# A change to a kernel

A Trainium2 kernel in raw Bass. Each change is traced through the code before it is run; then its result is given, and at the end why.

## The inputs

From the reference program:

~~~python
kernel_name = 'mk_macaron_d4_jaxref_r8_4f9ed2'
~~~

The reference program's inputs, by name, type and shape:

~~~text
L0_attn_x: float32 [4, 256, 256]
L0_attn_w_qkv: float32 [256, 768]
L0_attn_w_out: float32 [256, 256]
L0_attn_ln_scale: float32 [16]
L0_attn_ln_bias: float32 [16]
L0_ffn_lut: float32 [16]
L0_ffn_gate_idx: int32 [688, 256]
L0_ffn_up_idx: int32 [688, 256]
L0_ffn_down_idx: int32 [256, 688]
L1_attn_freqs: float32 [256, 32, 2]
L1_attn_wq_w: float32 [2048, 256]
L1_attn_wq_b: float32 [2048]
L1_attn_wkv_a_w: float32 [64, 256]
L1_attn_wkv_b_w: float32 [4096, 64]
L1_attn_norm_w: float32 [64]
L1_attn_out_w: float32 [256, 2048]
L1_attn_out_b: float32 [256]
L1_ffn_W_router: float32 [256, 8]
L1_ffn_We_gate: float32 [8, 256, 176]
L1_ffn_We_up: float32 [8, 256, 176]
L1_ffn_We_down: float32 [8, 176, 256]
L1_ffn_Ws_gate: float32 [256, 352]
L1_ffn_Ws_up: float32 [256, 352]
L1_ffn_Ws_down: float32 [352, 256]
L2_attn_Wq: float32 [256, 2048]
L2_attn_Wk: float32 [256, 2048]
L2_attn_Wv: float32 [256, 2048]
L2_attn_Wa: float32 [256, 16]
L2_attn_ba: float32 [16]
L2_attn_Wb: float32 [256, 16]
L2_attn_bb: float32 [16]
L2_attn_Wg: float32 [256, 2048]
L2_attn_Wo: float32 [2048, 256]
L2_attn_qcw: float32 [2048, 4]
L2_attn_qcb: float32 [2048]
L2_attn_kcw: float32 [2048, 4]
L2_attn_kcb: float32 [2048]
L2_attn_vcw: float32 [2048, 4]
L2_attn_vcb: float32 [2048]
L2_attn_ln_w: float32 [128]
L2_attn_ln_b: float32 [128]
L2_ffn_gate_w: float32 [64, 256]
L2_ffn_gate_up_proj: float32 [64, 256, 192]
L2_ffn_down_proj: float32 [64, 96, 256]
L2_ffn_shared_gate_w: float32 [192, 256]
L2_ffn_shared_up_w: float32 [192, 256]
L2_ffn_shared_down_w: float32 [256, 192]
L3_attn_wq: float32 [256, 256]
L3_attn_wk: float32 [256, 64]
L3_attn_wv: float32 [256, 64]
L3_attn_wo: float32 [256, 256]
L3_attn_wiq: float32 [256, 16]
L3_attn_wik: float32 [256, 16]
L3_attn_cwa: float32 [16]
L3_attn_cwb: float32 [16]
L3_ffn_w_up_q: int32 [1024, 256]
L3_ffn_w_up_scale: float32 [1024, 4]
L3_ffn_b_up: float32 [1024]
L3_ffn_w_up_lora_a: float32 [256, 16]
L3_ffn_w_up_lora_b: float32 [16, 1024]
L3_ffn_w_down_q: int32 [256, 1024]
L3_ffn_w_down_scale: float32 [256, 16]
L3_ffn_b_down: float32 [256]
L3_ffn_w_down_lora_a: float32 [1024, 16]
L3_ffn_w_down_lora_b: float32 [16, 256]
~~~

## The kernel

This version passes the check below. Parts that the changes do not touch are left out, as marked.

~~~python
import math
from contextlib import ExitStack
import concourse.bass as bass
from concourse import mybir
ALU = mybir.AluOpType
ACT = mybir.ActivationFunctionType
F32 = mybir.dt.float32
I32 = mybir.dt.int32
BF16 = mybir.dt.bfloat16
AX_X = mybir.AxisListType.X
AX_XY = mybir.AxisListType.XY
P = 128
BATCH, SEQ, D = 4, 256, 256
TOKENS = BATCH * SEQ
# ... lines 15 to 19 left out
LARGEST = 3e38
# ... lines 21 to 25 left out
class Stage:
# ... lines 27 to 32 left out
    def sb(self, name, shape, dt=F32):
        return self.ctx.enter_context(self.nc.sbuf_tensor(f"{self.name}_{name}_{self.seen}", shape, dt))
    def ps(self, name, shape, dt=F32):
        return self.ctx.enter_context(self.nc.psum_tensor(f"{self.name}_{name}_{self.seen}", shape, dt))
# ... lines 37 to 52 left out
class Core:
    def __init__(self, nc, ctx):
        def sb(name, shape, dt=F32):
            return ctx.enter_context(nc.sbuf_tensor(name, shape, dt))
# ... lines 57 to 61 left out
        self.before = sb("before", [P, P])
        self.upto = sb("upto", [P, P])
        self.after = sb("after", [P, P])
# ... lines 65 to 74 left out
    def clear_rows(self, sp, rows):
        for n in range(2):
            flat = rows[n].rearrange("(p r) d -> p (r d)", p=P)
# ... lines 78 to 85 left out
def start_stage(nc, core, x_in):
    with Stage(nc, "start") as st:
# ... lines 88 to 91 left out
        def _(sp):
            for q, x_loaded in enumerate(core.x_loaded):
# ... lines 94 to 116 left out
def norm_stage(nc, core, kept=None, prefetch=None, x_loaded=None):
    with Stage(nc, "norm") as st:
# ... lines 119 to 155 left out
        def _(act):
            act.wait_ge(mean_var_done, TILES)
            act.activation(sd[:], mean_var[:, :, 1], ACT.Sqrt, bias=core.norm_eps[:]).then_inc(sd_done, 1)
            for h in range(HALVES):
                act.wait_ge(turned, KC * per_half * (h + 1))
                act.copy(core.xnT[:, 0, h * HALF:(h + 1) * HALF], turn[:, 0, h, :])
# ... lines 162 to 176 left out
def l0_ffn_stage(nc, core, name, w):
    with Stage(nc, name) as st:
# ... lines 179 to 193 left out
        def _(pe):
# ... lines 195 to 205 left out
            def down(u):
                for h in range(HALVES):
                    pe.wait_ge(hidden_ready, 2 * u + h + 1)
                    rows = min(F0, INTER0 - u * F0)
                    for c in range(KC):
                        mm = pe.matmul(ps_down[c][h][:], w[0:rows, u, IN0 + c * P:IN0 + (c + 1) * P],
                                       hidden[u % 2][0:rows, h * HALF:(h + 1) * HALF],
# ... lines 213 to 221 left out
            for q, bank in enumerate(turn_banks):
# ... lines 223 to 231 left out
        def _(act):
# ... lines 233 to 238 left out
            for h in range(HALVES):
                act.wait_ge(down_done, UNITS0 + h)
                act.copy(sums[:, 0, h * HALF:(h + 1) * HALF], ps_down[0][h][:]).then_inc(sums_ready[0], 1)
        @block.vector
        def _(dve):
# ... lines 244 to 255 left out
            for q, bank in enumerate(turn_banks):
# ... lines 257 to 276 left out
def l0_decode_ffn_stage(nc, core, name, w, lut, in_idx, out_idx, idle=None):
# ... lines 278 to 285 left out
    with Stage(nc, name) as st:
# ... lines 287 to 320 left out
        def columns(v):
            return slice(v % 2 * PART, (v % 2 + 1) * PART)
        def leaf_of(v, k):
            return w[:, v // 2, columns(v)] if k == ROOT else leaf[k - (k > ROOT)][:]
        def mask(bit):
# ... lines 326 to 347 left out
        def _(pe):
            def up(u, h):
# ... lines 350 to 352 left out
                for g, bank in enumerate(banks(u, h)):
# ... lines 354 to 358 left out
            def down(u, h):
                rows = rows_of(u)
                pe.wait_ge(hidden_ready, 2 * u + h + 1)
                for c in range(KC):
                    mm = pe.matmul(ps_down[c][h][:], w[0:rows, u, IN0 + c * P:IN0 + (c + 1) * P],
                                   hidden[u % 2][0:rows, h * HALF:(h + 1) * HALF],
# ... lines 365 to 373 left out
            for q, bank in enumerate(turn_banks):
# ... lines 375 to 383 left out
        def _(act):
# ... lines 385 to 403 left out
            def make_mask(v, bit):
                if bit == OUTER:
# ... lines 406 to 408 left out
                    act.activation(mask(bit), fold[1][:], ACT.Relu, bias=above_outer, scale=-1.0)\
                        .then_inc(mask_ready[bit], 1)
                elif bit == HIGH:
# ... lines 412 to 414 left out
                    act.activation(mask(bit), fold[0][:], ACT.Relu, bias=above_high, scale=-1.0)\
                        .then_inc(mask_ready[bit], 1)
                else:
                    act.wait_ge(joined, joined_by(v, OUTER))
                    act.activation(mask(bit), idx[:, v // 2, columns(v)], ACT.Relu, bias=above_tall)\
# ... lines 420 to 446 left out
            for h in range(HALVES):
                act.wait_ge(down_done, 2 * (UNITS0 - 1) + h + 1)
                act.copy(sums[:, 0, h * HALF:(h + 1) * HALF], ps_down[0][h][:]).then_inc(sums_ready[0], 1)
        @block.vector
        def _(dve):
# ... lines 452 to 461 left out
            def join(v, wanted):
                for n, (bit, into, taken) in enumerate(JOINS):
# ... lines 464 to 468 left out
                    else:
                        made = [m for m, (_, x, _) in enumerate(JOINS[:n]) if x in (into, taken)]
                        dve.wait_ge(joined, len(JOINS) * v + max(made) + 1)
                    dve.copy_predicated(leaf_of(v, into), mask(bit).bitcast(I32), leaf_of(v, taken)).then_inc(joined, 1)
# ... lines 473 to 499 left out
            for q, bank in enumerate(turn_banks):
# ... lines 501 to 506 left out
class AttentionWeights:
    def __init__(self, nc, ctx, name, columns):
        def sb(tensor, shape):
            return ctx.enter_context(nc.sbuf_tensor(f"{name}_{tensor}", shape, F32))
# ... lines 511 to 519 left out
class Asked:
    def __init__(self, nc, ctx, name, shapes):
        self.at = [ctx.enter_context(nc.sbuf_tensor(f"{name}_{tensor}", shape, F32)) for tensor, shape in shapes]
# ... lines 523 to 527 left out
def rope_qkv_stage(nc, core, name, held, heads, qk, v_cols, v_view):
    N = heads * HEAD
    with Stage(nc, name) as st:
# ... lines 531 to 548 left out
        def _(pe):
            pe.wait_ge(loaded, 32)
            for t in range(TILES):
# ... lines 552 to 554 left out
                for bank, lo, hi in ((ps_qk[t % 2], 0, N), (ps_v[t % 2], N, N + v_cols)):
                    for c in range(KC):
                        mm = pe.matmul(bank[:, 0:hi - lo], core.xnT[:, c, t * P:(t + 1) * P], w[:, c, lo:hi],
# ... lines 558 to 560 left out
        def _(act):
            for t in range(TILES):
# ... lines 563 to 566 left out
                act.copy(raw[t % 2][:], ps_qk[t % 2][:, 0:N]).then_inc(raw_ready, 1)
                width = v_view(t).shape[-1]
                act.copy(v_view(t), ps_v[t % 2][:, 0:v_cols].rearrange("p (h d) -> p h d", d=width))\
# ... lines 570 to 601 left out
def turn_stage(nc, core, name, src, chunks, dst, affine=None):
    with Stage(nc, name) as st:
# ... lines 604 to 618 left out
        def _(act):
            if affine is not None:
                act.wait_ge(affine.loaded, affine.all)
            for t in range(0, TILES, 2):
                act.wait_ge(turned, t + 1)
                out, bank = dst[:, :, t * P:(t + 1) * P], banks[t % 4][:, 0:chunks, :]
                if affine is None:
                    act.copy(out, bank).then_inc(copied[0], 1)
# ... lines 627 to 641 left out
def project_stage(nc, core, name, oT, held):
    with Stage(nc, name) as st:
# ... lines 644 to 648 left out
        def _(pe):
            pe.wait_ge(loaded, 16)
            for t in range(TILES):
                for c in range(KC):
                    mm = pe.matmul(banks[t // 2][:, t % 2, :], oT[:, c, t * P:(t + 1) * P], w[:, c, :],
# ... lines 654 to 661 left out
def l0_head_norm_stage(nc, core, qk, wt, folded):
# ... lines 663 to 665 left out
    with Stage(nc, "head_norm") as st:
# ... lines 667 to 680 left out
        wk_g = st.sb("wk_g", [P, HEADS1, LATENT])
# ... lines 682 to 692 left out
        def _(pool):
# ... lines 694 to 703 left out
            pool.tensor_tensor(wk_g[:], wt.wk[:], metric[:, 0, :].unsqueeze(2).broadcast_to([P, HEADS1, LATENT]),
                               ALU.mult).then_inc(wk_ready, 1)
        @block.tensor
        def _(pe):
            def fold_out(g):
# ... lines 709 to 711 left out
                for i in range(2):
                    for e in range(2):
                        h = 2 * (2 * g + i) + e
                        mm = pe.matmul(bank[e * LATENT:(e + 1) * LATENT, i * D:(i + 1) * D], wt.wv[:, h, :],
# ... lines 716 to 722 left out
            for g in range(4):
                for i in range(2):
                    p = 2 * g + i
                    for c in range(KC):
                        for e in range(2):
                            h = 2 * p + e
                            at = (i * KC + c) * P + e * LATENT
                            mm = pe.matmul(fold_q[g][:, at:at + LATENT], wt.wq[:, h, c * P:(c + 1) * P],
# ... lines 731 to 762 left out
        def _(act):
            def keep_q(g):
                act.wait_ge(q_folded, g + 1)
                act.copy(folded.q_fold[:, 2 * g:2 * g + 2].rearrange("p a c n -> p (a c n)"), fold_q[g][:])\
                    .then_inc(q_taken, 1)
            def keep_o(g):
                act.wait_ge(o_folded, g + 1)
                act.copy(folded.o_fold[:, 2 * g:2 * g + 2].rearrange("p a n -> p (a n)"),
# ... lines 771 to 785 left out
            for e in range(2):
                rows = slice(e * LATENT, (e + 1) * LATENT)
                act.copy(folded.q_bias[rows, :], ps_bias[rows, :, e])
            keep_o(3)
def l0_attention(nc, core, held, asked, wt, folded):
# ... lines 791 to 793 left out
    with ExitStack() as ctx:
        def sb(name, shape):
            return ctx.enter_context(nc.sbuf_tensor(f"l0a_{name}", shape, F32))
        v1 = sb("v1", [P, TILES, HEADS, WIDE])
        qkT = sb("qkT", [P, 2 * KC, TOKENS])
        with nc.sbuf_tensor("l0a_qk", [P, TILES, 2 * D], F32) as qk:
# ... lines 800 to 804 left out
        with Stage(nc, "l0_heads") as st:
            own = asked.at[1]
            own_k = [st.sb(f"own_k{i}", [P, ROWS, TOKENS]) for i in range(2)]
            NB = 3
# ... lines 809 to 811 left out
            raw = [st.sb(f"raw{i}", [P, SEQ]) for i in range(2)]
            inverse = [st.sb(f"inverse{i}", [P, 2, ROWS]) for i in range(2)]
            ps_s = [st.ps(f"ps_s{i}", [P, 2, HALF]) for i in range(NB)]
            ps_o = st.ps("ps_o", [P, HALF])
# ... lines 816 to 818 left out
            scored = st.sem("scored")
# ... lines 820 to 827 left out
            PAIRS = BATCH * HEADS // 2
            QUADS = PAIRS // 2
            block = st.block()
            def place(n):
                return n // 8, n // 2 % BATCH, (2 * (n % 2), 2 * (n % 2) + 1)
# ... lines 833 to 844 left out
            def _(pe):
                def scores(n):
                    group, b, heads = place(n)
                    for i, j in enumerate(heads):
# ... lines 849 to 851 left out
                        q = qkT[:, group // 2, b * SEQ:(b + 1) * SEQ]
                        k = own_k[group % 2][:, j, b * SEQ:(b + 1) * SEQ]
                        pe.matmul(ps_s[n % NB][:, i, 0:2 * P], k[:, 0:P], q, start=True, stop=True)
                        mm = pe.matmul(ps_s[n % NB][:, i, 2 * P:3 * P], k[:, P:2 * P], q[:, P:2 * P],
                                       start=True, stop=True)
                    mm.then_inc(scored, 1)
                def values(m):
# ... lines 859 to 862 left out
                    for k in range(2):
                        for j in range(ROWS):
                            mm = pe.matmul(ps_o[WIDE * j:WIDE * (j + 1), k * P:2 * P],
# ... lines 866 to 886 left out
            def _(act):
                def take(m):
# ... lines 889 to 891 left out
                    act.copy(raw[m % 2][:], ps_o[:, 0:SEQ]).then_inc(raw_ready, 1)
                for n in range(PAIRS + 4):
                    if n < PAIRS:
                        act.wait_ge(scored, n + 1)
                        if n >= NB:
                            act.wait_ge(fourth_ready, n - NB + 1)
                        act.activation(squares[n % NB][:].rearrange("p i k n -> p i (k n)"),
                                       ps_s[n % NB][:, :, 0:3 * P], ACT.Square).then_inc(squared, 1)
# ... lines 900 to 902 left out
            def _(dve):
# ... lines 904 to 918 left out
                def keep_own(group, j):
                    if group >= 2 and j == 0:
                        dve.wait_ge(scored, 8 * (group - 1))
# ... lines 922 to 940 left out
        oT = sb("oT", [P, KC, TOKENS])
        turn_stage(nc, core, "l0_turn_o", o, KC, oT)
        project_stage(nc, core, "l0_project", oT, held)
class Held:
    def __init__(self, nc, ctx, name, t, layer, experts, units, f):
        def sb(tensor, shape):
            return ctx.enter_context(nc.sbuf_tensor(f"{name}_{tensor}", shape, F32))
# ... lines 948 to 965 left out
def l1_experts_stage(nc, core, name, t, xn, rows, results, held, idle):
    E = EXPERTS1
    PADS = 8 - TOP1
# ... lines 969 to 973 left out
    with Stage(nc, name) as st:
        logit = st.sb("logit", [P, TILES, E + PADS])
# ... lines 976 to 1059 left out
        def _(sp):
# ... lines 1061 to 1063 left out
            for n, chunk in enumerate(chunks):
                sp.dma_start(xs[:, chunk.start:chunk.stop, :],
                             rows[chunk.start * P:chunk.stop * P].rearrange("(i p) d -> p i d", p=P))\
# ... lines 1067 to 1074 left out
        def _(pool):
            pool.memset(logit[:, :, E:], LARGEST).then_inc(padded, 1)
# ... lines 1077 to 1085 left out
            for k, source in enumerate((xn, xn_second)):
# ... lines 1087 to 1090 left out
            for k, source in enumerate((xn, xn_second)):
                pool.wait_ge(row_ready, k + 1)
                for i in range(TILES):
                    pool.indirect_dma_start(
                        rows[:, :], bass.IndirectOffsetOnAxis(row_at[:, k, i:i + 1], 0), source[:, i, :], None)\
# ... lines 1096 to 1104 left out
        def _(pe):
            def shared(s):
# ... lines 1107 to 1109 left out
                for j, bank in enumerate(shared_banks[s % 2]):
# ... lines 1111 to 1114 left out
            def shared_out_of(n):
# ... lines 1116 to 1118 left out
                for r in range(2):
                    at = slice((2 * n + r) * P, (2 * n + r + 1) * P)
# ... lines 1121 to 1198 left out
        def _(act):
            act.activation(spare[:], core.half_col[:], ACT.Exp).then_inc(table_ready, 1)
            for i in range(0, TILES, TILES // 2):
                act.copy(xn_second[:, i:i + TILES // 2, 0:D], xn[:, i:i + TILES // 2, 0:D]).then_inc(copied, 1)
            act.wait_ge(shifted, 1)
            act.activation(prob[:], prob[:], ACT.Exp).then_inc(exp_ready, 1)
            for s in range(SHARED):
                h, u = s // UNITS1, s % UNITS1
                for j, (kept, func) in enumerate(((shared_gate, ACT.Silu), (shared_up, ACT.Copy))):
# ... lines 1208 to 1210 left out
            for i in range(SORTED1 + 1):
# ... lines 1212 to 1216 left out
                if i >= 1:
# ... lines 1218 to 1220 left out
                    act.copy(hiddenT[(i - 1) % 2][:], bank_h[0:PART1, 0:2 * P].rearrange("p (j s) -> p j s", j=2))\
                        .then_inc(h_ready, 1)
        @block.vector
        def _(dve):
# ... lines 1225 to 1233 left out
            step(dve.tensor_copy(logit[:, :, 0:E], logits))
            settled()
            dve.wait_ge(padded, 1)
            for i in range(TILES):
                step(dve.max(best[:, i, :], logit[:, i, :]))
            settled()
            for i in range(TILES):
                step(dve.match_replace(marked[:, i, :], best[:, i, :], logit[:, i, :], -LARGEST))
            dve.tensor_tensor(prob[:], logit[:, :, 0:E], across(best[:, :, PADS]), ALU.subtract).then_inc(shifted, 1)
            settled()
            dve.tensor_scalar(chosen[:], marked[:, :, 0:E], -LARGEST, None, ALU.is_equal).then_inc(chosen_ready, 1)
# ... lines 1245 to 1279 left out
            for s in range(SHARED):
                h, u = s // UNITS1, s % UNITS1
                at = slice(h * HALF, (h + 1) * HALF)
# ... lines 1283 to 1303 left out
            def take_x(i):
# ... lines 1305 to 1309 left out
                if i % CHUNK == 0:
                    chunk = chunks[i // CHUNK]
                    at = slice(chunk.start, chunk.stop)
# ... lines 1313 to 1337 left out
LATENT = 64
# ... lines 1339 to 1342 left out
class L1Folded:
    def __init__(self, nc, ctx):
        def sb(name, shape):
            return ctx.enter_context(nc.sbuf_tensor(f"l1f_{name}", shape, F32))
        self.wa = sb("wa", [P, KC, LATENT])
        self.gain = sb("gain", [P, LATENT])
# ... lines 1349 to 1355 left out
class L1Weights:
    def __init__(self, nc, ctx):
        def sb(name, shape):
            return ctx.enter_context(nc.sbuf_tensor(f"l1w_{name}", shape, F32))
        self.columns = sb("columns", [P, 3, HEADS1])
        self.wk = sb("wk", [P, HEADS1, LATENT])
        self.wq = sb("wq", [P, HEADS1, D])
        self.wv = sb("wv", [P, HEADS1, LATENT])
# ... lines 1364 to 1373 left out
def l1_latent_stage(nc, core, wt, lat, latT):
    with Stage(nc, "latent") as st:
        eps = st.sb("eps", [P, 1])
        squares = st.sb("squares", [P, TILES, LATENT])
        plain = st.sb("plain", [P, TILES, LATENT])
# ... lines 1379 to 1381 left out
        ps = st.ps("ps", [P, TILES, LATENT])
# ... lines 1383 to 1394 left out
        def _(pool):
            pool.memset(eps[:], RMS_EPS).then_inc(eps_ready, 1)
            pool.memset(latT[:, 0, :], 0.0).then_inc(cleared, 1)
            pool.memset(latT[:, 1, :], 0.0).then_inc(cleared, 1)
# ... lines 1399 to 1413 left out
        def _(act):
# ... lines 1415 to 1418 left out
            act.activation(rms[:], total[:], ACT.Sqrt, bias=eps[:], scale=1.0 / LATENT).then_inc(rms_ready, 1)
            act.wait_ge(turned, 2)
            act.wait_ge(cleared, 2)
            for e in range(2):
                rows = slice(e * LATENT, (e + 1) * LATENT)
                act.copy(latT[rows, e, HALF:], turn[rows, 1, :])
        @block.vector
        def _(dve):
# ... lines 1427 to 1431 left out
            dve.tensor_tensor(plain[:], ps[:], inverse[:].unsqueeze(2).broadcast_to([P, TILES, LATENT]),
# ... lines 1433 to 1435 left out
            gain = wt.gain[:].unsqueeze(1).broadcast_to([P, TILES, LATENT])
# ... lines 1437 to 1441 left out
            for e in range(2):
                rows = slice(e * LATENT, (e + 1) * LATENT)
                dve.tensor_copy(latT[rows, e, 0:HALF], turn[rows, 0, :])
class WideProject:
    PARTS = 4
    def __init__(self, nc, weights):
        self.weights = weights
        self.per = weights.shape[0] // self.PARTS
        self.loaded = [nc.alloc_semaphore(f"wide_loaded{i}") for i in range(self.PARTS)]
# ... lines 1451 to 1453 left out
def wide_project_stage(nc, core, name, oT, project, early, heads, l3):
    w_up, w_down, up_q, up_scale, up_a, up_b, down_q, down_scale, down_a, down_b = l3
    with Stage(nc, name) as st:
# ... lines 1457 to 1497 left out
        def _(pe):
            def add_heads(t, some):
                for h in some:
                    mm = pe.matmul(banks[t % 4][:, t // 4, :], oT[:, h, t * P:(t + 1) * P], parts[h // per][:, h % per, :],
# ... lines 1502 to 1552 left out
def pair_project_stage(nc, core, name, oT, w, bias, pairs):
    with Stage(nc, name) as st:
        row = st.sb("row", [P, D])
# ... lines 1556 to 1564 left out
        def _(pe):
            for t in range(TILES):
                for p in range(pairs):
                    mm = pe.matmul(banks[t // 2][:, t % 2, :], oT[:, p, t * P:(t + 1) * P], w[:, p, :],
# ... lines 1569 to 1572 left out
            dve.wait_ge(bias_loaded, 16)
            dve.tensor_tensor(core.x[:], core.x[:], row[:].unsqueeze(1).broadcast_to([P, TILES, D]),
                              ALU.add).then_inc(bias_added, 1)
            dve.wait_ge(bias_added, 1)
            for q in range(4):
                dve.wait_ge(projected, 2 * q + 2)
                dve.tensor_tensor(core.x[:, 2 * q:2 * q + 2, :], core.x[:, 2 * q:2 * q + 2, :],
                                  banks[q][:], ALU.add)
# ... lines 1581 to 1587 stand in the diff
        lat = sb("lat", [P, TILES, 2, LATENT])
        latT = sb("latT", [P, 2, TOKENS])
        q_fold, q_bias, o_fold = wt.q_fold, wt.q_bias, wt.o_fold
        oT = sb("oT", [P, PAIRS1, TOKENS])
        l1_latent_stage(nc, core, wt, lat, latT)
        with Stage(nc, "l1_heads") as st:
            qT = [st.sb(f"qT{b}", [P, TOKENS]) for b in range(2)]
            mask = st.sb("mask", [P, 2 * P])
            logit = [st.sb(f"logit{i}", [P, 3 * P]) for i in range(4)]
            shift = st.sb("shift", [P, 4, 2])
            total = st.sb("total", [P, 4, 4])
            inverse = st.sb("inverse", [P, 2, 4])
            e = [st.sb(f"e{i}", [P, 3 * P]) for i in range(NE)]
            eT = [st.sb(f"eT{i}", [P, 3 * P]) for i in range(4)]
# ... lines 1602 to 1608 stand in the diff
            q_ready = st.sem("q_ready")
            scored = st.sem("scored")
            shift_ready = st.sem("shift_ready")
            exp_done = st.sem("exp_done")
            turned = st.sem("turned")
            eT_ready = st.sem("eT_ready")
            summed = st.sem("summed")
            inverse_ready = st.sem("inverse_ready")
            scaled = st.sem("scaled")
# ... lines 1618 to 1625 stand in the diff
            @block.sync
            def _(sp):
                idle(sp)
            @block.gpsimd
            def _(pool):
                pool.memset(mask[:], 0.0).then_inc(mask_step, 1)
                pool.wait_ge(mask_step, 1)
                pool.affine_select(out=mask[:, P:], in_=mask[:, P:], compare_op=ALU.is_ge, fill=MASKED, base=0,
                                   pattern=[[-1, P]], channel_multiplier=1).then_inc(mask_ready, 1)
                for m in range(2 * UNITS):
# ... lines 1636 to 1638 left out
                    for j, (lo, hi) in enumerate(PARTS):
                        at = 2 * j + i
                        pool.tensor_scalar(e[m % NE][:, lo:hi], e[m % NE][:, lo:hi], inverse[:, n % 2, at:at + 1], None,
                                           ALU.mult).then_inc(scaled, 1)
            @block.tensor
            def _(pe):
                def project(j):
                    if j > 0:
                        pe.wait_ge(q_ready, j)
                    for c in range(KC):
                        mm = pe.matmul(ps_q[:], q_fold[:, j // 2, c, :],
                                       core.xnT[:, c, (j % 2) * HALF:(j % 2 + 1) * HALF],
                                       start=(c == 0), stop=(c == KC - 1))
                    mm.then_inc(q_done, 1)
# ... lines 1653 to 1664 stand in the diff
                        pe.wait_ge(eT_ready, m - 1)
                    for j in range(3):
                        tr = pe.transpose(ps_t[m % 2][:, j * P:(j + 1) * P], e[m % NE][:, j * P:(j + 1) * P],
                                          core.ident[:])
# ... lines 1669 to 1680 stand in the diff
                            if k == 1:
                                mm.then_inc(summed, 1)
                project(0)
                project(1)
                for n in range(UNITS + 3):
                    if n < UNITS:
                        scores(n)
                    if 2 <= n < UNITS + 2:
                        turn(2 * (n - 2))
                        turn(2 * (n - 2) + 1)
                    if n < UNITS and project_at(n) is not None:
                        project(project_at(n))
                    if n >= 3:
                        values(n - 3)
            @block.scalar
            def _(act):
                def take_q(j):
                    p = j // 2
                    act.wait_ge(q_done, j + 1)
                    if p >= 2:
                        act.wait_ge(scored, 2 * BATCH * (p - 1))
                    act.activation(qT[p % 2][:, (j % 2) * HALF:(j % 2 + 1) * HALF], ps_q[:], ACT.Identity,
# ... lines 1703 to 1709 stand in the diff
                        act.wait_ge(inverse_ready, n - 3)
                    for j, (lo, hi) in enumerate(PARTS):
                        at = 2 * j + m % 2
                        act.activation(e[m % NE][:, lo:hi], logit[m % 4][:, lo:hi], ACT.Exp,
                                       bias=shift[:, m % 4, j:j + 1], scale=-1.0,
                                       accum_out=total[:, n % 4, at:at + 1]).then_inc(exp_done, 1)
# ... lines 1716 to 1722 stand in the diff
                    if n < UNITS:
                        exps(2 * n)
                        exps(2 * n + 1)
                    if n < UNITS and project_at(n) is not None:
                        take_q(project_at(n))
                    if n >= 3:
                        take_o(n - 3)
# ... lines 1730 to 1745 stand in the diff
                    if m >= 4:
                        dve.wait_ge(summed, 2 * (m // 2 - 1))
                    dve.tensor_copy(eT[m % 4][:], ps_t[m % 2][:, 0:3 * P]).then_inc(eT_ready, 1)
                def invert(n):
                    dve.wait_ge(exp_done, 4 * (n + 1))
                    if n >= 2:
                        dve.wait_ge(scaled, 4 * (n - 1))
# ... lines 1753 to 1762 left out
        pair_project_stage(nc, core, "l1_project", oT, o_fold, b_out, PAIRS1)
# ... lines 1764 to 1768 left out
CHUNKS2 = SEQ // P
LOG_BEFORE, LOG_UPTO, B, NEG_B, NEG_BG, TO_END, FROM_START = range(7)
COLUMNS = 7
def l2_decay_stage(nc, core, asked, table, rows_out):
    with Stage(nc, "decay") as st:
        w, row = asked.at
# ... lines 1775 to 1780 left out
        rows = st.sb("rows", [P, P])
        ps = st.ps("ps", [P, TILES, 2 * HEADS2])
# ... lines 1783 to 1800 left out
        def _(sp):
            sp.wait_ge(rows_ready, 1)
            sp.dma_start(rows_out.rearrange("h t p -> (h t) p"), rows[:]).then_inc(stored, 16)
# ... lines 1804 to 1819 left out
        def _(act):
# ... lines 1821 to 1829 left out
            for i, x in enumerate((ps_upto, ps_before, ps_after)):
                act.activation(sums[:, i], x, ACT.Exp).then_inc(exp_ready, 1)
        @block.vector
        def _(dve):
# ... lines 1834 to 1851 left out
            dve.tensor_copy(rows[:], ps_rows).then_inc(rows_ready, 1)
# ... lines 1853 to 1861 left out
def l2_fill_counts():
# ... lines 1863 to 1892 left out
    return {(bank, what, h): n + 1 for bank, uses in order.items() for n, (what, h) in enumerate(uses)}
def l2_heads_stage(nc, core, w_heads, conv_heads, table, rows, affine, first_w, conv, oT, w, spare, project_out):
# ... lines 1895 to 1897 left out
    TOP, LOW = slice(0, WIDE), slice(WIDE, P)
    BLOCKS = [slice(q * BK, (q + 1) * BK) for q in range(P // BK)]
    B0, B1, B2, B3 = BLOCKS
    PAIR = 2 * P + BK
    SY = BATCH
    S = range(SY)
# ... lines 1904 to 1908 left out
    with Stage(nc, "l2_heads") as st:
        row = st.sb("row", [P, BATCH, CHUNKS2, P])
# ... lines 1911 to 1913 left out
        padded = [st.sb(f"padded{i}", [P, BATCH, PAD + SEQ]) for i in range(3)]
        taps = [st.sb(f"taps{i}", [P, BATCH, SEQ]) for i in range(3)]
# ... lines 1916 to 1941 left out
        bank = [[st.ps(f"bank{c}{i}", [P, SY, P]) for i in range(3)] for c in range(2)]
# ... lines 1943 to 1999 left out
        def _(sp):
# ... lines 2001 to 2006 left out
            def load_row(p):
                if p >= 1:
                    sp.wait_ge(gap_ready, 4 * p)
                sp.dma_start(row[:].rearrange("p s c n -> p (s c n)"),
                             rows[p].rearrange("t n -> (t n)").partition_broadcast(P))\
# ... lines 2012 to 2022 left out
        def _(pe):
# ... lines 2024 to 2203 left out
            for t in range(TILES // 2):
                if t % 2 == 0:
                    pe.wait_ge(read[EARLY_BANK[t // 2]], EARLY_READS[t // 2])
                for a in range(4):
                    if a == 0 and t == 0:
                        pe.wait_ge(gated, 4)
                    mm = pe.matmul(early_sum(t), oT[:, a, t * P:(t + 1) * P], first_part[:, a, :],
# ... lines 2211 to 2216 left out
        def _(act):
            def take(p, which, what, half):
# ... lines 2219 to 2223 left out
                src = bank_of.rearrange("p (s n) -> p s n", n=SEQ)
                act.copy(padded[which][:, 2 * half:2 * half + 2, PAD:], src)
# ... lines 2226 to 2252 left out
            def keep_z(c, h):
                act.wait_ge(read[f"b{c}0"], nth[f"b{c}0", "z", h])
                for q, at in ((B0, 0), (B1, BK)):
                    last = act.copy(z[c][q, :, at:at + BK], mz[c][q, :, 1, :])
                last.then_inc(z_ready[c], 1)
            def take_x(c, h):
                name = f"b{c}1"
                act.wait_ge(filled[name], nth[name, "x", h])
                act.copy(Y[c][B2, :, B3], bank[c][1][B2, :, 0:BK]).then_inc(low_ready[c], 1)
                act.copy(z[c][B1, :, 0:BK], bank[c][1][B1, :, 0:BK])
                act.copy(Y[c][B0, :, B1], bank[c][1][B0, :, 0:BK]).then_inc(read[name], 1)
            def take_corner(c, h):
                name = f"b{c}1"
                act.wait_ge(filled[name], nth[name, "corner", h])
                act.copy(Y[c][TOP, :, LOW], bank[c][1][TOP, :, 0:WIDE]).then_inc(read[name], 1)
# ... lines 2268 to 2273 left out
            def whole(name, what, h, dst):
                act.wait_ge(filled[name], nth[name, what, h])
                act.copy(flat(dst[:]), flat(tile_of_bank[name][:])).then_inc(read[name], 1)
# ... lines 2277 to 2342 left out
        def _(dve):
            WHAT = {K: "k", Q: "q", V: "v"}
            def convolve(p, which, j):
# ... lines 2346 to 2351 left out
                dve.scalar_tensor_tensor(out=taps[which][:], in0=padded[which][:, :, j:j + SEQ],
# ... lines 2353 to 2429 left out
            def gate_o(h):
# ... lines 2431 to 2434 left out
                dve.scalar_tensor_tensor(out=oT[:, h, :], in0=gate[h % 2][:], scalar=1.0, in1=shaped[:],
# ... lines 2436 to 2513 left out
            for i, name in enumerate(EARLY_BANK):
# ... lines 2515 to 2568 left out
def l2_attention(nc, core, rows, w_gates, b_gates, w_heads, conv_heads, ln_w, ln_b, w_out, l3):
    with ExitStack() as ctx:
        oT = ctx.enter_context(nc.sbuf_tensor("l2a_oT", [P, HEADS2, TOKENS], F32))
# ... lines 2572 to 2576 left out
        with nc.sbuf_tensor("l2a_table", [P, HEADS2, COLUMNS, TILES], F32) as table:
            with ExitStack() as early:
# ... lines 2579 to 2584 left out
                l2_decay_stage(nc, core, gates, table, rows)
            l2_heads_stage(nc, core, w_heads, conv_heads, table, rows, affine, first_w, conv, oT, w, l3[:2], project)
        wide_project_stage(nc, core, "l2_project", oT, project, w, HEADS2, l3)
def l2_experts_stage(nc, core, name, t, xn, results, cleared, held):
    E, S = EXPERTS2, CAPACITY2
# ... lines 2590 to 2593 left out
    PADS = 8 - TOP2
    UNKNOWN = float(4 * TOKENS)
    BOTH = (slice(0, S), slice(S, P))
    UNITS = HALVES * SHARED2
    with Stage(nc, name) as st:
        logit = st.sb("logit", [P, TILES, E + PADS])
# ... lines 2600 to 2620 left out
        row = st.sb("row", [P, GROUPS, PAIRS])
# ... lines 2622 to 2658 left out
        shift_ready = st.sem("shift_ready")
        exp_done = st.sem("exp_done")
# ... lines 2661 to 2696 left out
        def _(sp):
# ... lines 2698 to 2712 left out
            rows = results.rearrange("(t p k) d -> t p k d", p=P, k=TOP2)
            for i in range(TILES):
                if i >= 2 * SETS:
                    sp.wait_ge(back_added, 2 * TOP2)
                sp.dma_start(back[i % (2 * SETS)], rows[i]).then_inc(back_loaded[i], 16)
        @block.gpsimd
        def _(pool):
            pool.memset(logit[:, :, E:], LARGEST).then_inc(padded, 1)
# ... lines 2721 to 2756 left out
        def _(pe):
# ... lines 2758 to 2766 left out
            def shared_out_of(n):
# ... lines 2768 to 2772 left out
                for r in range(2):
                    at = slice((2 * n + r) * P, (2 * n + r + 1) * P)
# ... lines 2775 to 2889 left out
            for n, i in enumerate(BY_PE):
# ... lines 2891 to 2896 left out
        def _(act):
            act.activation(shift[:, 0:1], core.half_col[:], ACT.Exp).then_inc(table_ready, 1)
            act.wait_ge(shift_ready, 1)
            for i in range(TILES):
                act.activation(prob[:, i, :], logit[:, i, 0:E], ACT.Exp, bias=shift[:, i:i + 1],
                               accum_out=total[:, i:i + 1]).then_inc(exp_done, 1)
            for s in range(UNITS):
                h, u = s // SHARED2, s % SHARED2
                at = slice(h * HALF, (h + 1) * HALF)
# ... lines 2906 to 2909 left out
                act.copy(shared_up[:, u, at], banks[1][0:F2, :]).then_inc(shared_taken, 1)
            def take_x(g):
# ... lines 2912 to 2914 left out
                for c in range(KC):
                    act.copy(xgT[g % 2][:, c, :], bank_x[c][:]).then_inc(x_read, 1)
            take_x(0)
            for g in range(GROUPS):
# ... lines 2919 to 2927 left out
                act.copy(hiddenT[b][:], bank_r[0:F2, :]).then_inc(h_ready, 1)
# ... lines 2929 to 2932 left out
                for i in range(2):
                    act.wait_ge(e_filled, 2 * g + i + 1)
                    act.copy(eo[b][:, 2 * i:2 * i + 2, :], bank_e[i][:]).then_inc(eo_ready, 1)
            act.wait_ge(weights_ready, 1)
            for n, i in enumerate(BY_PE):
# ... lines 2938 to 2941 left out
        def _(dve):
# ... lines 2943 to 2948 left out
            def one_hot(g, q):
# ... lines 2950 to 2953 left out
                for i in range(0, TILES, TILES // pieces):
                    some = slice(i, i + TILES // pieces)
# ... lines 2956 to 2959 left out
            def locate(g, pairs=slice(0, PAIRS)):
# ... lines 2961 to 2990 left out
            for j, half in enumerate(BOTH):
# ... lines 2992 to 2994 left out
            step(dve.tensor_copy(logit[:, :, 0:E], logits))
            settled()
            dve.wait_ge(padded, 1)
            for i in range(TILES):
                step(dve.max(best[:, i, :], logit[:, i, :]))
            settled()
            dve.wait_ge(table_ready, 1)
            dve.tensor_scalar(shift[:], best[:, :, PADS], -1.0, None, ALU.mult).then_inc(shift_ready, 1)
            for i in range(TILES):
                step(dve.match_replace(marked[:, i, :], best[:, i, :], logit[:, i, :], -LARGEST))
            settled()
            dve.tensor_scalar(chosen[:], marked[:, :, 0:E], -LARGEST, None, ALU.is_equal).then_inc(chosen_ready, 1)
# ... lines 3007 to 3018 left out
            locate(0, slice(0, 1))
            one_hot(0, 2)
            locate(0, slice(1, 2))
            one_hot(0, 3)
            locate(0, slice(2, 3))
            one_hot(1, 0)
            locate(0, slice(3, 4))
# ... lines 3026 to 3038 left out
            for g in range(GROUPS):
# ... lines 3040 to 3050 left out
                if g == 0:
                    dve.wait_ge(exp_done, TILES)
# ... lines 3053 to 3063 left out
            for s in range(UNITS):
                h, u = s // SHARED2, s % SHARED2
                at = slice(h * HALF, (h + 1) * HALF)
# ... lines 3067 to 3088 left out
def l1_ffn(nc, core, name, t, n, idle=None):
# ... lines 3090 to 3092 left out
        norm_stage(nc, core, xn, prefetch=held.load)
# ... lines 3094 to 3098 left out
        norm_stage(nc, core, xn, prefetch=held.load)
# ... lines 3100 to 3107 left out
BLOCKS3 = SEQ // WIN
PER3 = P // WIN
def l3_ffn_stage(nc, core, name, w_up, w_down, b_up, b_down, idle=None, out=None):
    with Stage(nc, name) as st:
        bias = st.sb("bias", [P, CHUNKS3])
        row = st.sb("row", [P, D])
        hidden = st.sb("hidden", [P, CHUNKS3, TOKENS])
        NB = 4
# ... lines 3116 to 3180 left out
def l3_attention(nc, core, held, asked):
    SCALE = 1.0 / float(HEAD) ** 0.5
    GROUP = P // HEAD
    with ExitStack() as ctx:
        def sb(name, shape):
            return ctx.enter_context(nc.sbuf_tensor(f"l3a_{name}", shape, F32))
        qk = sb("qk", [P, TILES, (HEADS + KV3) * HEAD])
        v = sb("v", [P, TILES, KV3, HEAD])
        qT = sb("qT", [P, KC, TOKENS])
        oT = sb("oT", [P, KC, TOKENS])
        rope_qkv_stage(nc, core, "l3_qkv", held, HEADS + KV3, qk, KV3 * HEAD, lambda t: v[:, t, :, :])
        turn_stage(nc, core, "l3_turn", qk, KC, qT)
        with Stage(nc, "l3_heads") as st:
            taste, rows, inside = asked.at
            diagonal = st.sb("diagonal", [P, P])
            term = [st.sb(f"term{b}", [P, 2, KV3, HEAD]) for b in range(2)]
            logit = st.sb("logit", [P, TILES, 2 * KV3])
# ... lines 3198 to 3202 left out
            both = st.sb("both", [P, TILES, 2, KV3])
# ... lines 3204 to 3206 left out
            packed = st.sb("packed", [P, BATCH, KC, 2, P])
# ... lines 3208 to 3216 left out
            ps_s = [st.ps(f"ps_s{b}", [P, HALF]) for b in range(2)]
            ps_t = st.ps("ps_t", [P, HALF])
            ps_o = [st.ps(f"ps_o{b}", [P, HALF]) for b in range(2)]
# ... lines 3220 to 3233 left out
            scored = st.sem("scored")
# ... lines 3235 to 3243 left out
            o_copied = st.sem("o_copied")
# ... lines 3245 to 3260 left out
            def _(pe):
                pe.wait_ge(asked.loaded, asked.all)
                pe.wait_ge(logit_ready, TILES)
                for t in range(TILES):
                    tr = pe.transpose(ps_a[0:R, t // 4, (t % 4) * P:(t % 4 + 1) * P], logit[:, t, :], core.ident[:])
# ... lines 3266 to 3271 left out
                for b in range(BATCH):
# ... lines 3273 to 3285 left out
                def scores(t):
# ... lines 3287 to 3289 left out
                    for g in range(KC):
                        mm = pe.matmul(ps_s[t % 2][:, g * P:(g + 1) * P], qT[:, g, t * P:(t + 1) * P],
                                       packed[:, t // 2, g, 0, :], start=True, stop=True)
                    mm.then_inc(scored, 1)
# ... lines 3294 to 3301 left out
                def values(t):
                    pe.wait_ge(probT_ready, t + 1)
                    if t >= 2:
                        pe.wait_ge(o_copied, t - 1)
                    for g in range(KC):
                        mm = pe.matmul(ps_o[t % 2][:, g * P:(g + 1) * P], packed[:, t // 2, g, 1, :],
# ... lines 3308 to 3317 left out
            def _(act):
                act.wait_ge(shifted, 1)
                act.activation(share[:], share[:], ACT.Exp).then_inc(exp_ready, 1)
                def copy_o(t):
                    act.wait_ge(summed, t + 1)
                    act.copy(oT[:, :, t * P:(t + 1) * P], ps_o[t % 2][:, 0:D].rearrange("p (c n) -> p c n", c=KC))\
                        .then_inc(o_copied, 1)
                for t in range(TILES):
# ... lines 3326 to 3329 left out
                    if t >= 1:
# ... lines 3331 to 3333 left out
                        act.copy(probT[(t - 1) % 2][:].rearrange("p c n -> p (c n)"), ps_t[:, 0:D])\
# ... lines 3335 to 3338 left out
                act.copy(probT[(TILES - 1) % 2][:].rearrange("p c n -> p (c n)"), ps_t[:, 0:D])\
# ... lines 3340 to 3343 left out
            def _(pool):
                pool.wait_ge(asked.loaded, asked.all)
                pool.tensor_copy(diagonal[:].rearrange("p (h d) -> p h d", d=HEAD), across(rows[:], GROUP, HEAD))\
# ... lines 3347 to 3352 left out
            def _(dve):
# ... lines 3354 to 3359 left out
                for t in range(TILES):
# ... lines 3361 to 3366 left out
                    dve.tensor_reduce(logit[:, t, :].rearrange("p (a h) -> p a h", a=2), term[t % 2][:], AX_X,
# ... lines 3368 to 3387 left out
                for b in range(BATCH):
# ... lines 3389 to 3393 left out
                def shift(t):
                    dve.wait_ge(scored, t + 1)
                    dve.tensor_reduce(head_peak[:, t, :], per_head(ps_s[t % 2][:, 0:D]), AX_X, ALU.max)\
# ... lines 3397 to 3400 left out
                    dve.tensor_tensor(per_head(z[t % 2][:]), per_head(ps_s[t % 2][:, 0:D]),
# ... lines 3402 to 3418 left out
        project_stage(nc, core, "l3_project", oT, held)
def build(nc, t, out):
    with ExitStack() as ctx:
        core = Core(nc, ctx)
# ... lines 3423 to 3425 left out
        with nc.sbuf_tensor("l0_w", [P, UNITS0, IN0 + D], F32) as w:
# ... lines 3427 to 3566 left out
~~~

## The check

Each version is built for the chip and then run in the instruction-level simulator with its race detector on. The run must end, and the outputs must be finite and agree with the reference within bounds. A version can fail by a data race, a semaphore race, a deadlock, NaN or inf, wrong values, a read of memory that it has not written, or a refusal by the build. The simulator fills memory that was never written with NaN and refuses most reads of bytes that still belong to an earlier tile.

## Change 1, to the kernel above

~~~diff
--- before.py
+++ after.py
@@ -1581,7 +1581,7 @@
 def l1_attention(nc, core, wt, b_out, idle):
     UNITS = PAIRS1 * BATCH
     NE = 6
-    NS = 3
+    NS = 4
     with ExitStack() as ctx:
         def sb(name, shape):
             return ctx.enter_context(nc.sbuf_tensor(f"l1a_{name}", shape, F32))
@@ -1602,7 +1602,7 @@
             ps_q = st.ps("ps_q", [P, HALF])
             ps_s = [st.ps(f"ps_s{i}", [P, HALF]) for i in range(NS)]
             ps_t = [st.ps(f"ps_t{i}", [P, HALF]) for i in range(2)]
-            ps_o = [st.ps(f"ps_o{i}", [P, SEQ]) for i in range(2)]
+            ps_o = st.ps("ps_o", [P, SEQ])
             mask_step = st.sem("mask_step")
             mask_ready = st.sem("mask_ready")
             q_done = st.sem("q_done")
@@ -1618,8 +1618,8 @@
             o_copied = st.sem("o_copied")
             block = st.block()
             PARTS = ((0, P), (P, 3 * P))
-            def score_bank(n, j):
-                return ps_s[(2 * n + j) % 3]
+            def score_bank(n, i):
+                return ps_s[(2 * n + i) % NS]
             def project_at(n):
                 p, b = n // BATCH, n % BATCH
                 return 2 * (p + 1) + b - 1 if b in (1, 2) and p + 1 < PAIRS1 else None
@@ -1653,12 +1653,16 @@
                 def scores(n):
                     p, b = n // BATCH, n % BATCH
                     pe.wait_ge(q_ready, 2 * p + b // 2 + 1)
-                    for j, width in enumerate((P, 2 * P)):
-                        if 2 * n + j >= 3:
-                            pe.wait_ge(shift_ready, 2 * (2 * n + j - 2))
-                        pe.matmul(score_bank(n, j)[:, 0:2 * width],
-                                  qT[p % 2][:, b * SEQ + j * P:b * SEQ + (j + 1) * P],
-                                  latT[:, :, b * SEQ:b * SEQ + width], start=True, stop=True).then_inc(scored, 1)
+                    if n >= 2:
+                        pe.wait_ge(shift_ready, 4 * (n - 1))
+                    for j, (lo, hi) in enumerate(PARTS):
+                        for i in range(2):
+                            rows = slice(i * LATENT, (i + 1) * LATENT)
+                            mm = pe.matmul(score_bank(n, i)[:, lo:hi],
+                                      qT[p % 2][rows, b * SEQ + j * P:b * SEQ + (j + 1) * P],
+                                      latT[rows, i, b * SEQ:b * SEQ + hi - lo], start=True, stop=True)
+                            if j == 1:
+                                mm.then_inc(scored, 1)
                 def turn(m):
                     pe.wait_ge(scaled, 2 * (m + 1))
                     if m >= 2:
@@ -1669,12 +1673,12 @@
                     tr.then_inc(turned, 1)
                 def values(n):
                     b = n % BATCH
-                    if n >= 2:
-                        pe.wait_ge(o_copied, n - 1)
+                    if n >= 1:
+                        pe.wait_ge(o_copied, n)
                     pe.wait_ge(eT_ready, 2 * n + 2)
                     for k in range(2):
                         for i in range(2):
-                            mm = pe.matmul(ps_o[n % 2][i * LATENT:(i + 1) * LATENT, k * P:],
+                            mm = pe.matmul(ps_o[i * LATENT:(i + 1) * LATENT, k * P:],
                                            lat[:, 2 * b + k, i, :],
                                            eT[(2 * n + i) % 4][:, 2 * k * P:(2 + k) * P],
                                            start=(k == 0), stop=(k == 1))
@@ -1703,7 +1707,7 @@
                                    bias=q_bias[:, p:p + 1]).then_inc(q_ready, 1)
                 def exps(m):
                     n = m // 2
-                    act.wait_ge(shift_ready, 4 * n + 3 + m % 2)
+                    act.wait_ge(shift_ready, 2 * m + 2)
                     if m >= NE:
                         act.wait_ge(turned, m - NE + 1)
                     if n >= 4:
@@ -1716,7 +1720,7 @@
                 def take_o(n):
                     p, b = n // BATCH, n % BATCH
                     act.wait_ge(summed, 2 * (n + 1))
-                    act.copy(oT[:, p, b * SEQ:(b + 1) * SEQ], ps_o[n % 2][:]).then_inc(o_copied, 1)
+                    act.copy(oT[:, p, b * SEQ:(b + 1) * SEQ], ps_o[:]).then_inc(o_copied, 1)
                 take_q(0)
                 take_q(1)
                 for n in range(UNITS + 3):
@@ -1730,16 +1734,14 @@
             @block.vector
             def _(dve):
                 def peaks(n):
-                    for j, (lo, hi) in enumerate(PARTS):
-                        dve.wait_ge(scored, 2 * n + j + 1)
-                        for i in range(2):
-                            m = 2 * n + i
-                            if m >= 4:
-                                dve.wait_ge(exp_done, 2 * (m - 3))
-                            width = hi - lo
-                            dve.tensor_tensor_reduce(logit[m % 4][:, lo:hi],
-                                                     score_bank(n, j)[:, i * width:(i + 1) * width],
-                                                     mask[:, 2 * P - width:], -1.0, LARGEST, ALU.add, ALU.min,
+                    for i in range(2):
+                        m = 2 * n + i
+                        dve.wait_ge(scored, m + 1)
+                        if m >= 4:
+                            dve.wait_ge(exp_done, 2 * (m - 3))
+                        for j, (lo, hi) in enumerate(PARTS):
+                            dve.tensor_tensor_reduce(logit[m % 4][:, lo:hi], score_bank(n, i)[:, lo:hi],
+                                                     mask[:, 2 * P - (hi - lo):], -1.0, LARGEST, ALU.add, ALU.min,
                                                      shift[:, m % 4, j:j + 1]).then_inc(shift_ready, 1)
                 def copy_eT(m):
                     dve.wait_ge(turned, m + 1)
~~~

### Trace

1. The diff, hunk by hunk.
- `NS` goes from 3 to 4, so there are four `ps_s` banks.
- `ps_o` goes from a list of two [P, SEQ] tiles to one tile.
- `score_bank(n, i)` returns `ps_s[(2n+i) % NS]`, now keyed by head i rather than query part j.
- `scores(n)`: one wait on `shift_ready`, then four K=64 matmuls over row halves of `qT` and `latT`. `scored` is incremented at j == 1.
- `values(n)`: waits for `o_copied` >= n and writes the single `ps_o`.
- `exps(m)`: waits for `shift_ready` >= 2m+2.
- `take_o` reads the single `ps_o`.
- `peaks(n)`: i is the outer loop and j the inner one, with waits on `scored` m+1 and `exp_done` 2(m-3).

2. PSUM space. A [P, 512] fp32 tile takes 2 KiB, one bank. The new stage holds `ps_q` 1, `ps_s` 4, `ps_t` 2 and `ps_o` 1 KiB. That is 7.5 banks, or 8 if every tile is rounded to a bank. The old stage held 1+3+2 banks plus two 1 KiB tiles, 7 or 8. The seven full banks come first, so `ps_o` starts in the eighth and shares with no `ps_s` tile. The visible part of `Core` defines only an SBUF helper. It fits in eight banks.

3. Shapes in `scores`. `PARTS` is (0,128), (128,384).
- For j=0 the output is `[:, 0:128]`, lhsT is `qT[rows, b*SEQ : b*SEQ+128]` with 64 partitions and 128 columns, and rhs is `latT[rows, i, b*SEQ : b*SEQ+128]`.
- For j=1 the output is `[:, 128:384]`, lhsT holds queries 128..255, and rhs ends at `b*SEQ + 384 - 128`, so it is 256 wide.

Both operands start at partition 0 or 64 together, which are legal row tiles. Each output stays within 512 columns.

4. Are the values the same? The old matmul contracted 128 rows against `latT[:, :, ...]`. The latent stage clears both planes with `pool.memset(latT[:, 0, :], 0.0)` and its partner, then fills only `latT[rows, e, ...]` with `rows` = e*64..e*64+63. The rows dropped now therefore contributed zero. The rows kept are written over 0:HALF by Vector and over HALF: by Scalar. Head i of the pair still meets its own half of `qT`, so the products match.

5. Could two row tiles write one bank together, which the Trainium skill's PSUM page says raises a collision? Banks for n=0 are 0 (i=0) and 1 (i=1), for n=1 they are 2 and 3, and for n=2 they are 0 and 1 again. An even bank always takes rows 0..63 and an odd bank rows 64..127. Adjacent issues are (j0,i0) to bank 0, (j0,i1) to bank 1, (j1,i0) to bank 0 and (j1,i1) to bank 1. Every concurrent pair from different row tiles lies in different banks, because NS = 4 keeps the parity.

6. Does the second `start=True` in a bank harm the first part? It clears written bits for the whole bank in the quadrants touched, but not data. Columns 0:128 are complete after one matmul, and nothing accumulates on them later. `l0_heads` in the passing code issues two starts into one region and reads both, so the simulator accepts the pattern.

7. `scored` counts. Each unit adds 2: the first at (j1,i0), the second at (j1,i1). `peaks` waits m+1 = 2n+1+i. At n=0, i=0 it waits for 1, reached when (j1,i0) finishes, and (j0,i0) was issued earlier. The Trainium skill's TensorE page says matmuls start and complete in program order, so both parts of bank 0 have landed. Meanwhile the tensor engine may write (j1,i1) to bank 1, not the bank being read. At n=5, i=1 the wait is 12, the second increment of unit 5. `take_q` still waits `2 * BATCH * (p - 1)`: for p=2 that is 8, all of units 0..3, the last readers of `qT[0]`. The final increment of a unit is on its last matmul, so no read of `qT` follows it.

8. Reuse of score banks. `peaks` adds 4 per unit to `shift_ready`. `scores(n)` waits `4 * (n - 1)` for n >= 2: n=2 waits for 4 (unit 0), n=3 for 8 (unit 1), n=31 would wait for 120 (unit 29). Banks at n were last used at n-2, so the wait is exact. The removed per-j wait asked 4n-2 by its last part, so the new one is looser and adds no blocking.

9. `exps(m)`. In the new order, (m, j=0) gives count 2m+1 and (m, j=1) gives 2m+2. The wait 2m+2 covers both parts of `logit[m % 4]` and both `shift` entries: m=0 waits for 2, m=1 for 4, m=7 for 16. The old formula, 4n+3+m%2, matched the old order only and is properly replaced.

10. Reuse of `logit` and `shift`. `exp_done` gets 2 per m. At m=4 `peaks` waits for 2, which is m=0 done; at m=9 it waits for 12, which is m=5 done. The wait stands before both j writes, so hoisting it loses nothing. The mask slices are `mask[:, 128:]` for j=0 and `mask[:, 0:]` for j=1, as before. Each instruction takes one PSUM input, the mask being in SBUF. The wait for `mask_ready` stands among lines left out, and `peaks` never held it.

11. The single `ps_o`. `values(n)` for n >= 1 waits `o_copied` >= n, so copies 0..n-1 have finished before the first write. `take_o(n)` waits `summed` >= 2(n+1), both closing matmuls of unit n. Tensor writes and Scalar reads of that bank strictly alternate. The two i outputs lie in different quadrants, so each k=0 start clears only its own bits, and k=1 adds on columns 128..255.

12. Does the tighter `o_copied` wait make a cycle? At tensor iteration n, `values(n-3)` needs `take_o(n-4)`, which Scalar runs in iteration n-1 after `exps` of unit n-1 and perhaps `take_q`.
- Those `exps` need `peaks(n-1)`, fed by `scores(n-1)` already issued. They also need `turned` up to 2n-6 (iteration n-1 reaches 2n-4) and `inverse_ready` n-4, which is unit n-5.
- `take_q` needs `project` of iteration n-1, issued before.
- `take_o(n-4)` needs `values(n-4)`, issued in iteration n-1.
- On Vector, `copy_eT` of unit u waits for the sums of unit u-2. Only u >= n-1 would need `values(n-3)`, and unit n-1 is scored, exponentiated and turned after `peaks(n-1)`.

The Vector loop itself is left out, but no printed dependence closes a cycle. At n=4, `values(1)` needs `take_o(0)`, done in Scalar iteration 3. At the end, `values(UNITS-1)` in iteration UNITS+2 needs `take_o(UNITS-2)` from iteration UNITS+1, where no `exps` remain.

13. Other users of the renamed things. Every printed use of `ps_o` in this stage lost its index, and both callers of `score_bank` pass i. Only the tensor engine increments `scored` and only Vector increments `shift_ready`, so each threshold has one ordered source.

14. Weighing. No fault was found. The riskiest new access is the row-tiled score write, held to separate banks by `ps_s[(2 * n + i) % NS]` with `NS = 4` and kept off live reads by `pe.wait_ge(shift_ready, 4 * (n - 1))`. Next comes the single `ps_o`, closed by `pe.wait_ge(o_copied, n)`. The version is expected to pass.

Verdict before the run: it passes the check (chance of passing: 91 in 100).

### Result

The version passed the check. It also gave the right result on a Trainium2 chip.

## Why change 1 passed

A near version failed with a data race:

~~~text
PsumBankConflict: PSUM bank conflict (core 0): DVE READ(l1_heads_ps_s0_5110) and the earlier PE WRITE(l1_heads_ps_s0_5110) both use PSUM bank 1, partitions 0-31, and nothing orders them: the earlier instruction is PE instruction #1016 and engine DVE is only synchronized with PE instructions through #1014.
Prior Instruction I-5315 :  PE Matmult out=[dt.float32@l1_heads_ps_s0_5110_set+128:[[512, 128], [1, 256]]] in=[dt.float32@l1a_latT_set:[[2048, 64], [1, 256]], dt.float32@l1_heads_qT0_5110_set+128:[[1024, 64], [1, 128]]] start_tensor_calc=True stop_tensor_calc=True tile_size=(64, 128) tile_position=(0, 0)  update:S[l1_heads_scored_5110]++1
[cut]
~~~

From that version to this one (the hunks that bear on the fault; 3 others are left out):

~~~diff
--- before.py
+++ after.py
@@ -1659,7 +1659,9 @@
                         for i in range(2):
                             rows = slice(i * LATENT, (i + 1) * LATENT)
-                            pe.matmul(score_bank(n, i)[:, lo:hi],
+                            mm = pe.matmul(score_bank(n, i)[:, lo:hi],
                                       qT[p % 2][rows, b * SEQ + j * P:b * SEQ + (j + 1) * P],
-                                      latT[rows, i, b * SEQ:b * SEQ + hi - lo], start=True, stop=True).then_inc(scored, 1)
+                                      latT[rows, i, b * SEQ:b * SEQ + hi - lo], start=True, stop=True)
+                            if j == 1:
+                                mm.then_inc(scored, 1)
                 def turn(m):
                     pe.wait_ge(scaled, 2 * (m + 1))
@@ -1701,10 +1703,10 @@
                     act.wait_ge(q_done, j + 1)
                     if p >= 2:
-                        act.wait_ge(scored, 4 * BATCH * (p - 1))
+                        act.wait_ge(scored, 2 * BATCH * (p - 1))
                     act.activation(qT[p % 2][:, (j % 2) * HALF:(j % 2 + 1) * HALF], ps_q[:], ACT.Identity,
                                    bias=q_bias[:, p:p + 1]).then_inc(q_ready, 1)
                 def exps(m):
                     n = m // 2
-                    act.wait_ge(shift_ready, 4 * n + 3 + m % 2)
+                    act.wait_ge(shift_ready, 2 * m + 2)
                     if m >= NE:
                         act.wait_ge(turned, m - NE + 1)
@@ -1733,14 +1735,12 @@
             def _(dve):
                 def peaks(n):
-                    for j, (lo, hi) in enumerate(PARTS):
-                        for i in range(2):
-                            m = 2 * n + i
-                            dve.wait_ge(scored, 4 * n + 2 * j + i + 1)
-                            if m >= 4:
-                                dve.wait_ge(exp_done, 2 * (m - 3))
-                            width = hi - lo
-                            dve.tensor_tensor_reduce(logit[m % 4][:, lo:hi],
-                                                     score_bank(n, i)[:, lo:hi],
-                                                     mask[:, 2 * P - width:], -1.0, LARGEST, ALU.add, ALU.min,
+                    for i in range(2):
+                        m = 2 * n + i
+                        dve.wait_ge(scored, m + 1)
+                        if m >= 4:
+                            dve.wait_ge(exp_done, 2 * (m - 3))
+                        for j, (lo, hi) in enumerate(PARTS):
+                            dve.tensor_tensor_reduce(logit[m % 4][:, lo:hi], score_bank(n, i)[:, lo:hi],
+                                                     mask[:, 2 * P - (hi - lo):], -1.0, LARGEST, ALU.add, ALU.min,
                                                      shift[:, m % 4, j:j + 1]).then_inc(shift_ready, 1)
                 def copy_eT(m):
~~~

The deciding place is the score bank. `score_bank(n, i)` now puts both query parts of one head in a single bank: columns 0:128 from j=0 and 128:384 from j=1. The PSUM page's rule is that two engines must be kept apart by bank and quadrant, not by address.

The near version put `.then_inc(scored, 1)` on every matmul, and `peaks` ran j outermost with `dve.wait_ge(scored, 4 * n + 2 * j + i + 1)`. At n=0, j=0, i=0 that wait is 1. It covers only the first matmul, while the third, (j1,i0), still has to write the same bank. The message names that pair. PE #1016 writes `ps_s0` at `+128` through `tile_position=(0, 0)`, while DVE is synchronized only through #1014. That they are the third and first score matmuls of unit 0 is likely; the printed operands do not name n.

Here the increment stands under `if j == 1:`, and `dve.wait_ge(scored, m + 1)` precedes both reads of head i. Count 2n+i+1 arrives with the last write to that bank, and the TensorE page has matmuls complete in program order. The next writer, unit n+2, waits `pe.wait_ge(shift_ready, 4 * (n - 1))`.

In the passing kernel each score matmul had a bank of its own, chosen by j, so one increment per matmul sufficed.

The trace in hindsight. The forecast was right. Step 7 decided it: (j1,i0) is the last write to its bank and carries the increment that `peaks` awaits. Steps 8 and 9 close reuse and the changed `exps` threshold.

One clause of step 12 is false: "unit n-1 is scored, exponentiated and turned after `peaks(n-1)`". Scoring comes first, since `peaks(n-1)` waits for `scored` 2n-1 and 2n; only the exponentials and turns follow. The cycle argument survives this.

Step 12 also rested on the left-out Vector loop, and step 10 left the `mask_ready` wait unseen. The run settles both doubts, and the chip result was right too.

To carry over. When several matmuls that used separate PSUM banks are packed into one, check that the reader's semaphore count cannot be reached before the last write to that bank and quadrant has completed, or that every later write there waits for the reader, even where the columns read are already complete.
